# A change to a kernel

A Trainium2 kernel in raw Bass. Each change is traced through the code before it is run; then its result is given, and at the end why.

## The inputs

The reference program's inputs, by name, type and shape:

~~~text
x: float32 [32, 64, 128]
ctx_1024: float32 [32, 64, 128]
L0_xattn_Wq: float32 [128, 128]
L0_xattn_Wk: float32 [128, 128]
L0_xattn_Wv: float32 [128, 128]
L0_xattn_Wo: float32 [128, 128]
L0_ffn_gate_w: float32 [8, 128]
L0_ffn_experts_gate_up: float32 [8, 352, 128]
L0_ffn_experts_down: float32 [8, 128, 176]
L0_ffn_shared_gate_w: float32 [352, 128]
L0_ffn_shared_up_w: float32 [352, 128]
L0_ffn_shared_down_w: float32 [128, 352]
L0_ffn_shared_expert_gate_w: float32 [1, 128]
L1_xattn_Wq: float32 [128, 128]
L1_xattn_bq: float32 [128]
L1_xattn_Wk: float32 [128, 128]
L1_xattn_bk: float32 [128]
L1_xattn_Wv: float32 [128, 128]
L1_xattn_bv: float32 [128]
L1_ffn_w1: float32 [128, 512]
L1_ffn_b1: float32 [512]
L1_ffn_w2: float32 [512, 128]
L1_ffn_b2: float32 [128]
~~~

## The kernel

This version passes the check below. Parts that the changes do not touch are left out, as marked.

~~~python
from contextlib import ExitStack
import numpy as np
import concourse.bass as bass
from concourse import mybir
F32 = mybir.dt.float32
F32R = mybir.dt.float32r
I32 = mybir.dt.int32
ALU = mybir.AluOpType
ACT = mybir.ActivationFunctionType
AX_X = mybir.AxisListType.X
P = 128
BATCH, SEQ = 32, 64
NT = BATCH * SEQ // P
NPAIR = NT // 2
PW = 2 * P
HEADS, HD = 16, 8
NEXP, TOPK = 8, 2
INTER = 176
SHARED = 352
UNITS = NEXP + SHARED // INTER
UW = 2 * INTER
HC = -(-UNITS * INTER // P)
HPAD = HC * P
FF = 512
FC = FF // P
EPS = 1e-5
SCALE0 = HD ** -0.5
REPEAT0 = 3
QUANT = 256.0
KNOT = 64
W_Q0, W_K0, W_K1, W_Q1, W_V, W_UP = 0, 128, 256, 384, 512, 768
W_DOWN = W_UP + FF
W_GATE = W_DOWN + FF
W_EARLY = W_UP
NGATE = 10
W_COLS = W_GATE + NGATE
C_ID, C_WO, C_BV, C_MASK, C_TRI, C_ONES = 0, 128, 256, 384, 388, 452
C_BQ = C_ONES + 64
C_BK, C_B1 = C_BQ + 1, C_BQ + 2
C_COLS = C_B1 + FC + 1
WARM_UP = 7
ROUTE_STEPS = 14
def pair(g):
    return bass.ds(g * PW, PW)
def one(t):
    return bass.ds(t, 1)
def after(step, n):
    return not isinstance(step, int) or step >= n
def inside(step, n):
    return not isinstance(step, int) or 0 <= step < n
def steps(eng, first, lo, hi, stop, step, unroll=2):
    for k in range(first, lo):
        step(k, k % 2, k // 2)
    with eng.Fori(lo // unroll, hi // unroll) as r:
        for i in range(unroll):
            step(r * unroll + i, i % 2, r * (unroll // 2) + i // 2)
    for k in range(hi, stop):
        step(k, k % 2, k // 2)
def values_bank(t):
    return 2 if isinstance(t, int) and t == NT - 1 else 6
def bank_of(i, u):
    return (i * UNITS + u) % 4
def scores_bank(t):
    return 4 if isinstance(t, int) and t == 1 else 0
class Steps:
    def __init__(self, eng, sem, base=0):
        self.eng, self.sem, self.n = eng, sem, base
    def did(self, ins):
        ins.then_inc(self.sem, 1)
        self.n = self.n + 1
    def wait(self):
        self.eng.wait_ge(self.sem, self.n)
def two_layers(nc, x_d, ctx_d, w_d, gu_d, down_d, const_d, out_d):
    with ExitStack() as ctx:
        def sb(name, shape, dt=F32):
            return ctx.enter_context(nc.sbuf_tensor(name, shape, dt))
        def sem(name):
            return ctx.enter_context(nc.semaphore(name))
        x = sb("x", [P, NT, P])
        const = sb("const", [P, C_COLS])
        w_hi = sb("w_hi", [P, W_COLS], F32R)
        w_lo = sb("w_lo", [P, W_COLS], F32R)
        gu_hi = sb("gu_hi", [P, UNITS * UW], F32R)
        gu_lo = sb("gu_lo", [P, UNITS * UW], F32R)
        down_hi = sb("down_hi", [P, HC * P], F32R)
        down_lo = sb("down_lo", [P, HC * P], F32R)
        k1T = sb("k1T", [P, NT * P])
        v1 = sb("v1", [P, NT, P])
# ... lines 89 to 97 left out
        AR = 2 * HC * PW
        arena_r = sb("arena_r", [P, AR], F32R)
        AF = 20864
        arena_f = sb("arena_f", [P, AF])
        def carve(arena, sizes):
            at, out = 0, []
            for n in sizes:
                out.append(arena[:, at:at + n])
                at += n
            assert at <= arena.shape[1]
            return out
        (k0T, q0T, v0dup, gu_raw, down_raw, kexp_, q_st_, vblk_, prob_, probT_, rden, oT_, ctxT_) = carve(
            arena_f, [NT * P, NT * P, 2 * NT * P, UNITS * UW, HC * P, 2 * 512, 2 * P, 2 * 512, 2 * 1024,
                      2 * 1024, P, 2 * P, 2 * PW])
        v0dup = v0dup.rearrange("p (b f) -> p b f", f=P)
# ... lines 113 to 123 left out
        rowmax = sb("rowmax", [P, 2, 4, 4])
        hT_hi, hT_lo = (a.rearrange("p (c n) -> p c n", c=HC) for a in carve(arena_r, [HC * PW] * 2))
        hid_, act_, yT, lgT = carve(arena_f, [2 * HPAD, 2 * 2 * INTER, PW, PW])
        hid = hid_.rearrange("p (s n) -> p s n", s=2)
        silu = act_.rearrange("p (s n) -> p s n", s=4)
# ... lines 129 to 160 left out
        ps = ctx.enter_context(nc.psum_tensor("ps", [P, 8, 512], F32))
        S = {}
# ... lines 163 to 175 left out
        """.split():
            S[name] = sem(name)
        def hold(eng, name, value):
            eng.wait_ge(S[name], value)
            eng.sem_inc(S["held"], 1)
        def split3(pe, out, w, m_hi, m_lo, n=P, first=True):
            pe.matmul(out, w_hi[:, w:w + n], m_hi, start=first, stop=False)
            pe.matmul(out, w_lo[:, w:w + n], m_hi, start=False, stop=False)
            return pe.matmul(out, w_hi[:, w:w + n], m_lo, start=False, stop=True)
# ... lines 185 to 205 left out
        def _(pe):
# ... lines 207 to 243 left out
            def scores(t, s):
                pe.wait_ge(S["k_staged"], t + 1)
                pe.wait_ge(S["q_staged"], t + 1)
                for h4 in range(4):
                    if h4 % 2 == 0 and after(t, 2):
                        pe.wait_ge(S["diff_ready"], 2 * (t - 1 if after(t, 3) else 0) + h4 // 2 + 1)
                    rows = slice(32 * h4, 32 * h4 + 32)
                    for b in range(2):
                        mm = pe.matmul(ps[b * SEQ:(b + 1) * SEQ, scores_bank(t) + h4, 0:256],
                                       q_st[rows, s, b * SEQ:(b + 1) * SEQ],
                                       kexp_[rows, (2 * s + b) * 256:(2 * s + b + 1) * 256], start=True, stop=True)
                    if h4 % 2 == 1:
                        mm.then_inc(S["scores_done"], 1)
            def turn(t, s):
                pe.wait_ge(S["exp_done"], t + 1)
                for half in range(2):
                    if after(t, 1):
                        pe.wait_ge(S["probT_kept"], 2 * t - 1 + half)
                    for c in range(4):
                        cc = 4 * half + c
                        mm = pe.transpose(ps[:, 4 + half, c * P:(c + 1) * P],
                                          prob[:, s, cc * P:(cc + 1) * P], ident)
                    mm.then_inc(S["probT_done"], 1)
            def values(t, s):
                pe.wait_ge(S["probT_kept"], 2 * t + 2)
                pe.wait_ge(S["vblk_staged"], 2 * t + 2)
                bank = values_bank(t)
                if after(t, 1) and bank == 6:
                    pe.wait_ge(S["oT_ready"], t)
                for b in range(2):
                    q = slice(b * SEQ, (b + 1) * SEQ)
                    for kind in range(2):
                        for par in range(2):
                            for j in range(4):
                                w = vblk[:, s, b, 2 * j + par] if kind == 0 else ones32[:, par]
                                at = kind * P + b * SEQ
                                mm = pe.matmul(ps[32 * j:32 * j + 32, bank, at:at + SEQ], w,
                                               probT[:, s, 2 * j + par, q], start=(par == 0), stop=(par == 1))
                mm.then_inc(S["pv_done"], 1)
            def out_proj(t, s):
                pe.wait_ge(S["oT_ready"], t + 1)
                if after(t, 1):
                    pe.wait_ge(S["x1_ready"], t)
                pe.matmul(ps[:, 7, 0:P], oT[:, s], woT, start=True, stop=True).then_inc(S["wo_done"], 1)
            def attend(t, s, _):
                scores(t, s)
                turn(t - 1, 1 - s)
                values(t - 2, s)
                if inside(t - 3, NT):
                    out_proj(t - 3, 1 - s)
# ... lines 294 to 304 left out
            values(0, 0)
            steps(pe, 3, 4, NT, NT, attend, 4)
            def route_turn(g, s, bank=7):
                pe.wait_ge(S["gxn_ready"], g + 1)
                if after(g, 1):
                    pe.wait_ge(S["gl_diff"], 2 * g)
                    if after(g, 4):
                        pe.wait_ge(S["x2_ready"], 2 * (g - 3))
                for i in range(2):
                    mm = pe.transpose(ps[:, bank, i * P:(i + 1) * P], xn[:, s, i, :], ident)
                mm.then_inc(S["gxT_done"], 1)
            def route_logits(g, s, bank=7):
                pe.wait_ge(S["gxT_hi"], g + 1)
                pe.wait_ge(S["gxT_lo"], g + 1)
                split3(pe, ps[0:NGATE, bank, PW:2 * PW], W_GATE, xT_hi[:, s], xT_lo[:, s], NGATE).then_inc(S["glT_done"], 1)
            def route_back(g, bank=7):
                hold(pe, "glT_kept", g + 1)
                for i in range(2):
                    mm = pe.transpose(ps[:, bank, i * 16:i * 16 + NGATE], lgT[0:NGATE, i * P:(i + 1) * P],
                                      const[0:NGATE, C_ID:C_ID + NGATE])
                mm.then_inc(S["gl_done"], 1)
            def unit(t, s, i, u):
                n = t * UNITS + u
                if after(t, 1) or u >= 4:
                    pe.wait_ge(S["hid_ready"], n - 3)
                for k, (a, b) in enumerate(((xT_hi, gu_hi), (xT_hi, gu_lo), (xT_lo, gu_hi))):
                    mm = pe.matmul(ps[:, bank_of(i, u), 0:UW], a[:, s, i * P:(i + 1) * P], b[:, u * UW:(u + 1) * UW],
                                   start=(k == 0), stop=(k == 2))
                mm.then_inc(S["unit_done"], 1)
            def hid_turn(t, i, q, bank=None):
                if q == 0:
                    pe.wait_ge(S["hid_ready"], (t + 1) * UNITS)
                m = t * 4 + q
                if bank is None:
                    bank = 4 + q % 2
                    if after(t, 1) or q >= 2:
                        pe.wait_ge(S["hT_lo_ready"], m - 1)
                for c in range(4 * q, min(4 * q + 4, HC)):
                    mm = pe.transpose(ps[:, bank, (c % 4) * P:(c % 4 + 1) * P], hid[:, i, c * P:(c + 1) * P], ident)
                mm.then_inc(S["hT_done"], 1)
            def down(g, chunks=range(HC)):
                pe.wait_ge(S["hT_lo_ready"], (g + 1) * 8)
                pe.wait_ge(S["hT_hi_ready"], (g + 1) * 8)
                if after(g, 1):
                    pe.wait_ge(S["yT_kept"], g)
                for c in chunks:
                    cols = slice(c * P, (c + 1) * P)
                    o = ps[:, 6, 0:PW]
                    pe.matmul(o, down_hi[:, cols], hT_hi[:, c], start=(c == 0), stop=False)
                    pe.matmul(o, down_lo[:, cols], hT_hi[:, c], start=False, stop=False)
                    mm = pe.matmul(o, down_hi[:, cols], hT_lo[:, c], start=False, stop=(c == HC - 1))
                if c == HC - 1:
                    mm.then_inc(S["down_done"], 1)
            def down_back(g, bank=7):
                pe.wait_ge(S["yT_kept"], g + 1)
                for i in range(2):
                    mm = pe.transpose(ps[:, bank, PW + i * P:PW + (i + 1) * P], yT[:, i * P:(i + 1) * P], ident)
                mm.then_inc(S["y_done"], 1)
            def moe(g, s, _):
                last = not inside(g + 1, NPAIR)
                for u in range(UNITS):
                    if u == 2 and not after(g, 1):
                        out_proj(NT - 1, 1)
                        pe.wait_ge(S["gl_diff"], 2)
                    unit(g * 2, s, 0, u)
                    if u % 2 == 1 and u < 9 and after(g, 1):
                        hid_turn(g * 2 - 1, 1, u // 2)
                    if u == 3 and not after(g, 1):
                        pe.wait_ge(S["x1_ready"], NT)
                        route_turn(g + 1, 1 - s)
                    if u == 1 and not last and after(g, 1):
                        route_turn(g + 1, 1 - s)
                    if u == 5 and not last:
                        route_logits(g + 1, 1 - s)
                if after(g, 1):
                    down(g - 1, range(3))
                if not last:
                    route_back(g + 1)
                if after(g, 1):
                    down(g - 1, range(3, 9))
                if after(g, 2):
                    if not last:
                        pe.wait_ge(S["gl_diff"], 2 * g + 4)
                    down_back(g - 2)
                if after(g, 1):
                    down(g - 1, range(9, HC))
                for u in range(UNITS):
                    unit(g * 2 + 1, s, 1, u)
                    if u % 2 == 1 and u < 9:
                        hid_turn(g * 2, 0, u // 2)
                    if u == 2 and last:
                        pe.wait_ge(S["x2_ready"], 2 * (g - 1))
                        down_back(g - 1)
            pe.wait_ge(S["w_hi_ready"], 2)
            pe.wait_ge(S["w_lo_ready"], 2)
# ... lines 400 to 408 left out
            pe.wait_ge(S["w_low"], 2 * NT)
            steps(pe, 0, 2, NPAIR - 2, NPAIR, moe)
            def q1_turn(g, s):
                pe.wait_ge(S["axn_ready"], g + 1)
                if after(g, 1):
                    pe.wait_ge(S["axT_lo"], g)
                for i in range(2):
                    mm = pe.transpose(ps[:, 0, i * P:(i + 1) * P], xn[:, s, i, :], ident)
                mm.then_inc(S["axT_done"], 1)
            def q1_proj(g, s):
                pe.wait_ge(S["axT_hi"], g + 1)
                pe.wait_ge(S["axT_lo"], g + 1)
                if after(g, 1):
                    pe.wait_ge(S["aq_kept"], g)
                split3(pe, ps[:, 7, 0:PW], W_Q1, xT_hi[:, s], xT_lo[:, s]).then_inc(S["aq_done"], 1)
            def scores1(g, s):
                pe.wait_ge(S["aq_kept"], g + 1)
                pe.wait_ge(S["ak_staged"], g + 1)
                if after(g, 2):
                    pe.wait_ge(S["adiff"], g - 1)
                for i in range(2):
                    for b in range(2):
                        tok = slice(i * P + b * SEQ, i * P + (b + 1) * SEQ)
                        mm = pe.matmul(ps[b * SEQ:(b + 1) * SEQ, 2 + s, i * SEQ:(i + 1) * SEQ],
                                       q1T[:, s, tok], k1s[:, s, tok], start=True, stop=True)
                mm.then_inc(S["as_done"], 1)
            def p1_turn(g, s):
                pe.wait_ge(S["aexp_done"], g + 1)
                if after(g, 1):
                    pe.wait_ge(S["apT_kept"], g)
                for i in range(2):
                    mm = pe.transpose(ps[:, 4, i * P:(i + 1) * P], pblk[:, s, i], ident)
                mm.then_inc(S["apT_done"], 1)
            def values1(g, s):
                pe.wait_ge(S["apT_kept"], g + 1)
                if after(g, 2):
                    pe.wait_ge(S["x3_ready"], 2 * (g - 1))
                for i in range(2):
                    mm = pe.matmul(ps[:, 5 + s, i * P:(i + 1) * P], p1T[:, s, i], v1[:, g * 2 + i], start=True, stop=True)
                mm.then_inc(S["ao_done"], 1)
            def keep_warm(n, bank):
                for _ in range(n):
                    pe.matmul(ps[:, bank, 0:PW], w_hi[:, 0:P], w_hi[:, 0:PW], start=True, stop=True)
            def attend1(g, s, _):
                if inside(g + 1, NPAIR):
                    scores1(g + 1, 1 - s)
                if inside(g + 2, NPAIR):
                    q1_turn(g + 2, s)
                if inside(g, NPAIR):
                    p1_turn(g, s)
                keep_warm(4, 1)
                if inside(g + 2, NPAIR):
                    q1_proj(g + 2, s)
                if inside(g, NPAIR):
                    values1(g, s)
                keep_warm(4, 1)
            hid_turn(NT - 1, 1, 0)
            hid_turn(NT - 1, 1, 1)
            hid_turn(NT - 1, 1, 2, bank=2)
            hid_turn(NT - 1, 1, 3, bank=3)
            q1_turn(0, 0)
            pe.wait_ge(S["x2_ready"], NT - 2)
            q1_proj(0, 0)
            down(NPAIR - 1, range(HC // 2))
            pe.wait_ge(S["hT_lo_ready"], NPAIR * 8)
            scores1(0, 0)
            q1_turn(1, 1)
            down(NPAIR - 1, range(HC // 2, HC))
            q1_proj(1, 1)
            down_back(NPAIR - 1, 6)
            steps(pe, 0, 2, NPAIR - 2, NPAIR - 2, attend1)
            def ff_turn(g, s):
                pe.wait_ge(S["fxn_ready"], g + 1)
                if after(g, 1):
                    pe.wait_ge(S["fxT_hi"], g)
                    pe.wait_ge(S["fxT_lo"], g)
                for i in range(2):
                    mm = pe.transpose(ps[:, 7, i * P:(i + 1) * P], xn[:, s, i, :], ident)
                mm.then_inc(S["fxT_done"], 1)
            def ff_up(g, s):
                pe.wait_ge(S["fxT_hi"], g + 1)
                pe.wait_ge(S["fxT_lo"], g + 1)
                if after(g, 2):
                    pe.wait_ge(S["n_ready"], 4 * (g - 1))
                for c in range(FC):
                    split3(pe, ps[:, 2 * s + c // 2, (c % 2) * PW:(c % 2 + 1) * PW], W_UP + c * P,
                           xT_hi[:, s], xT_lo[:, s]).then_inc(S["up_done"], 1)
            def ff_down(g, s):
                pe.wait_ge(S["yq_hi_ready"], g + 1)
                pe.wait_ge(S["yq_lo_ready"], g + 1)
                if not after(g, 2):
                    pe.wait_ge(S["x3_ready"], NT)
                pe.wait_ge(S["oq_int"], g + 1)
                pe.wait_ge(S["x4_ready"], 2 * g + 2)
                for c in range(FC):
                    w = W_DOWN + c * P
                    o = ps[:, 5 + s, 0:PW]
                    pe.matmul(o, w_hi[:, w:w + P], yq_hi[:, s, c], start=(c == 0), stop=False)
                    pe.matmul(o, w_lo[:, w:w + P], yq_hi[:, s, c], start=False, stop=False)
                    mm = pe.matmul(o, w_hi[:, w:w + P], yq_lo[:, s, c], start=False, stop=(c == FC - 1))
                mm.then_inc(S["fd_done"], 1)
            def ff_back(g, s):
                pe.wait_ge(S["oq_ready"], g + 1)
                for i in range(2):
                    mm = pe.transpose(ps[:, 5 + s, PW + i * P:PW + (i + 1) * P], oq[:, s, i * P:(i + 1) * P], ident)
                mm.then_inc(S["fo_done"], 1)
            def feed(g, s, _):
                if inside(g + 2, NPAIR):
                    ff_turn(g + 2, s)
                    ff_up(g + 2, s)
                if inside(g - 2, NPAIR):
                    ff_back(g - 2, s)
                keep_warm(8, 4)
                if inside(g - 1, NPAIR):
                    ff_down(g - 1, 1 - s)
# ... lines 524 to 535 left out
            values1(NPAIR - 1, 1)
            steps(pe, 0, 2, NPAIR - 2, NPAIR + 2, feed)
        @block.scalar
        def _(act):
# ... lines 540 to 545 left out
            act.wait_ge(S["w_in"], 16)
            act.copy(w_hi[:, 0:W_EARLY], wraw[:, 0:W_EARLY]).then_inc(S["w_hi_ready"], 1)
            def context_high(g, s, half):
                act.wait_ge(S[f"ctx_in{s}"], 16 * (half + 1))
                if after(g, 2):
                    act.wait_ge(S["v_done"], 2 * (g - 1))
                src = ctxT[:, s].rearrange("p (b n) -> p b n", b=4).unsqueeze(2).broadcast_to([P, 4, 2, SEQ])
                act.copy(ctx_hi[:, s], src).then_inc(S["ctx_hi_ready"], 1)
            def keep_projections(g, s, half):
                if inside(g + 1, NPAIR):
                    context_high(g + 1, 1 - s, half + s)
                act.wait_ge(S["xT_done"], g + 1)
                act.copy(xT_hi[:, s], ps[:, 0, 0:PW]).then_inc(S["xT_hi_ready"], 1)
                act.wait_ge(S["k0_done"], g + 1)
                act.copy(k0T[:, pair(g)], ps[:, 2, 0:PW]).then_inc(S["k0_kept"], 1)
                act.wait_ge(S["k1_done"], g + 1)
                act.activation(k1T[:, pair(g)], ps[:, 3, 0:PW], ACT.Identity,
                               bias=const[:, C_BK:C_BK + 1]).then_inc(S["k1_kept"], 1)
                for i in range(2):
                    act.wait_ge(S["v_done"], 2 * g + i + 1)
                    src = ps[:, 4 + 2 * s + i, :].rearrange("p (b n) -> p b n", b=2)[:, :, 0:P]
                    act.copy(v0dup[:, bass.ds(g * 4 + 2 * i, 2), :], src).then_inc(S["v0_kept"], 1)
                act.wait_ge(S["q_done"], g + 1)
                act.copy(q0T[:, pair(g)], ps[:, 1, 0:PW]).then_inc(S["q_kept"], 1)
            context_high(0, 0, 0)
            act.wait_ge(S["const_in"], 16)
            keep_projections(0, 0, 0)
            act.wait_ge(S["w_rest_in"], 16)
            act.copy(w_hi[:, W_EARLY:W_COLS], wraw[:, W_EARLY:W_COLS]).then_inc(S["w_hi_ready"], 1)
            steps(act, 1, 2, NPAIR - 2, NPAIR, keep_projections)
            def keep_turned(t, s):
                for half in range(2):
                    act.wait_ge(S["probT_done"], 2 * t + half + 1)
                    if half == 0 and after(t, 2):
                        act.wait_ge(S["pv_done"], t - 1)
                    act.copy(probT[:, s, 4 * half:4 * half + 4].rearrange("p c n -> p (c n)"),
                             ps[:, 4 + half, :]).then_inc(S["probT_kept"], 1)
            def exps(t, s):
                act.wait_ge(S["diff_ready"], 2 * t + 2)
                act.activation(prob[:, s], prob[:, s], ACT.Exp, scale=SCALE0).then_inc(S["exp_done"], 1)
            def split_high(t):
                n, m = UNITS * UW // NT, HC * P // NT
                act.copy(gu_hi[:, bass.ds(t * n, n)], gu_raw[:, bass.ds(t * n, n)])
                act.copy(down_hi[:, bass.ds(t * m, m)], down_raw[:, bass.ds(t * m, m)]).then_inc(S["w_high"], 1)
            def stage_q(t, s):
                if after(t, 2):
                    act.wait_ge(S["scores_done"], 2 * (t - 1))
                act.copy(q_st[:, s], q0T[:, bass.ds(t * P, P)]).then_inc(S["q_staged"], 1)
            act.wait_ge(S["q_kept"], NPAIR + 1)
            stage_q(0, 0)
# ... lines 596 to 598 left out
            def attend(t, s, _):
                if not after(t, 3) and after(t, 2):
                    keep_turned(0, 0)
                if inside(t - 1, NT) and after(t, 2):
                    keep_turned(t - 1, 1 - s)
                if inside(t + 2, NT):
                    stage_q(t + 2, s)
                if inside(t, NT):
                    exps(t, s)
                if inside(t, NT):
                    split_high(t)
            steps(act, 0, 4, NT - 4, NT, attend, 4)
            def route_high(g, s, bank=7):
                act.wait_ge(S["gxT_done"], g + 1)
                act.copy(xT_hi[:, s], ps[:, bank, 0:PW]).then_inc(S["gxT_hi"], 1)
            def route_keep(g, bank=7):
                act.wait_ge(S["glT_done"], g + 1)
                act.copy(lgT[0:NGATE, :], ps[0:NGATE, bank, PW:2 * PW]).then_inc(S["glT_kept"], 1)
            def route_exp(g):
                act.wait_ge(S["gl_diff"], 2 * g + 2)
                act.activation(ge[:, :, 0:10], gd[:, :, 0:10], ACT.Exp).then_inc(S["gexp_done"], 1)
                act.activation(gl[:, :, 6], gd[:, :, 0], ACT.Silu)
            def silus(t, i, u):
                n = t * UNITS + u
                act.wait_ge(S["unit_done"], n + 1)
                if after(t, 1) or u >= 4:
                    act.wait_ge(S["hid_ready"], n - 3)
                b = bank_of(i, u)
                act.activation(silu[:, b], ps[:, b, 0:INTER], ACT.Silu).then_inc(S["silu_done"], 1)
            def keep_high(t, i, q, bank=None):
                act.wait_ge(S["hT_done"], t * 4 + q + 1)
                b = 4 + q % 2 if bank is None else bank
                n = min(4, HC - 4 * q)
                act.copy(hT_hi[:, 4 * q:4 * q + n, i * P:(i + 1) * P],
                         ps[:, b, 0:n * P].rearrange("p (c n) -> p c n", c=n)).then_inc(S["hT_hi_ready"], 1)
            def keep_y(g):
                act.wait_ge(S["down_done"], g + 1)
                act.copy(yT, ps[:, 6, 0:PW]).then_inc(S["yT_kept"], 1)
            def moe(g, s, _):
                last = not inside(g + 1, NPAIR)
                for u in range(UNITS):
                    silus(g * 2, 0, u)
                    if u % 2 == 1 and u < 9 and after(g, 1):
                        keep_high(g * 2 - 1, 1, u // 2)
                    if u == (2 if after(g, 1) else 4) and not last:
                        route_high(g + 1, 1 - s)
                    if u == 8 and not last:
                        route_keep(g + 1)
                if not last:
                    route_exp(g + 1)
                for u in range(UNITS):
                    silus(g * 2 + 1, 1, u)
                    if u == 0 and after(g, 1):
                        keep_y(g - 1)
                    if u % 2 == 1 and u < 9:
                        keep_high(g * 2, 0, u // 2)
            route_high(0, 0, 3)
            attend(NT, 0, NT // 2)
            act.wait_ge(S["vblk_staged"], 2 * NT)
            route_keep(0, 3)
            route_exp(0)
            steps(act, 0, 2, NPAIR - 2, NPAIR, moe)
            def q1_high(g, s):
                act.wait_ge(S["axT_done"], g + 1)
                act.copy(xT_hi[:, s], ps[:, 0, 0:PW]).then_inc(S["axT_hi"], 1)
            def q1_keep(g, s):
                act.wait_ge(S["aq_done"], g + 1)
                act.activation(q1T[:, s], ps[:, 7, 0:PW], ACT.Identity,
                               bias=const[:, C_BQ:C_BQ + 1]).then_inc(S["aq_kept"], 1)
            def exps1(g, s):
                act.wait_ge(S["adiff"], g + 1)
                act.wait_ge(S["pblk_zero"], 1)
                for b in range(2):
                    rows = slice(b * SEQ, (b + 1) * SEQ)
                    e = act.activation(pblk[rows, s, :, b * SEQ:(b + 1) * SEQ], pdiff[rows, s], ACT.Exp)
                e.then_inc(S["aexp_done"], 1)
            def keep_p1T(g, s):
                act.wait_ge(S["apT_done"], g + 1)
                act.copy(p1T[:, s].rearrange("p t k -> p (t k)"), ps[:, 4, 0:PW]).then_inc(S["apT_kept"], 1)
            def attend1(g, s, _):
                if inside(g + 2, NPAIR):
                    q1_high(g + 2, s)
                if inside(g, NPAIR):
                    keep_p1T(g, s)
                if inside(g + 1, NPAIR):
                    exps1(g + 1, 1 - s)
                if inside(g + 2, NPAIR):
                    q1_keep(g + 2, s)
            keep_high(NT - 1, 1, 0)
            keep_high(NT - 1, 1, 1)
            keep_high(NT - 1, 1, 2, bank=2)
            keep_high(NT - 1, 1, 3, bank=3)
            q1_high(0, 0)
            q1_keep(0, 0)
            q1_high(1, 1)
            exps1(0, 0)
            q1_keep(1, 1)
            keep_y(NPAIR - 1)
            steps(act, 0, 2, NPAIR - 2, NPAIR - 2, attend1)
            act.wait_ge(S["b_scaled"], 1)
            def ff_high(g, s):
                act.wait_ge(S["fxT_done"], g + 1)
                act.copy(xT_hi[:, s], ps[:, 7, 0:PW]).then_inc(S["fxT_hi"], 1)
            def ff_n(g, s):
                for c in range(FC):
                    if c % 2 == 0:
                        act.wait_ge(S["up_done"], g * 4 + c + 2)
                    if c == 0 and after(g, 2):
                        act.wait_ge(S["frac_ready"], g - 1)
                    act.activation(n_i[:, s, c * PW:(c + 1) * PW], ps[:, 2 * s + c // 2, (c % 2) * PW:(c % 2 + 1) * PW],
                                   ACT.Identity, bias=b_q[:, c:c + 1], scale=QUANT).then_inc(S["n_ready"], 1)
            def ff_gelu(g, s):
                act.wait_ge(S["base_ready"], g + 1)
                if after(g, 2):
                    act.wait_ge(S["y_ready"], g - 1)
                act.activation(g_lo[:, s], base_i[:, s], ACT.Gelu, scale=1 / QUANT).then_inc(S["glo_done"], 1)
                act.activation(g_hi[:, s], base_i[:, s], ACT.Gelu, scale=1 / QUANT,
                               bias=quarter[:]).then_inc(S["ghi_done"], 1)
            def ff_yhigh(g, s):
                act.wait_ge(S["y_ready"], g + 1)
                if after(g, 2):
                    act.wait_ge(S["fd_done"], g - 1)
                act.copy(yq_hi[:, s].rearrange("p c n -> p (c n)"), y_i[:, s]).then_inc(S["yq_hi_ready"], 1)
            def ff_out(g, s):
                act.wait_ge(S["fd_done"], g + 1)
                act.wait_ge(S["fo_done"], g + 1)
                act.activation(oq_i[:, s], ps[:, 5 + s, 0:PW], ACT.Identity,
                               bias=b_q[:, FC:FC + 1]).then_inc(S["oq_int"], 1)
                act.wait_ge(S["oq_int"], g + 3)
                act.activation(oq[:, s], oq_i[:, s], ACT.Copy, scale=1 / QUANT).then_inc(S["oq_ready"], 1)
# ... lines 729 to 746 left out
            ff_n(1, 1)
            steps(act, 0, 2, NPAIR - 2, NPAIR + 2, feed)
        @block.vector
        def _(dve):
# ... lines 751 to 756 left out
            def split_weights_low(cols, n):
                dve.wait_ge(S["w_hi_ready"], n)
                dve.tensor_tensor(w_lo[:, cols], wraw[:, cols], w_hi[:, cols].bitcast(F32),
                                  ALU.subtract).then_inc(S["w_lo_ready"], 1)
            def pair_stats(g, norm):
                for i in range(2):
                    dve.bn_stats(moments[:, i], x[:, g * 2 + i, :]).then_inc(S[f"moments{norm}"], 1)
                hold(dve, f"rstd{norm}", g + 1)
                hold(dve, f"moments{norm}", 2 * g + 2)
                for i in range(2):
                    dve.bn_aggr(meanvar[:, i], moments[:, i]).then_inc(S[f"stats{norm}"], 1)
            def normalise(g, s, ready, rstd_name):
                dve.wait_ge(S[rstd_name], g + 2)
                for i in range(2):
                    t = g * 2 + i
                    n = dve.tensor_scalar(xn[:, s, i], x[:, t, :], mean[:, one(t)], rstd[:, one(t)],
                                          ALU.subtract, ALU.mult)
                n.then_inc(S[ready], 1)
            def low_part(out, src, high, done):
                return dve.tensor_tensor(out, src, high.bitcast(F32), ALU.subtract).then_inc(S[done], 1)
            def keep_projections(g, s, _):
# ... lines 778 to 786 left out
                if inside(g + 2, NPAIR):
                    pair_stats(g + 2, 0)
                if inside(g, NPAIR):
                    keep_values(g, s)
            def keep_values(g, s):
                for i in range(2):
                    dve.wait_ge(S["v0_kept"], 2 * g + i + 5)
                    for b in range(2):
                        rows = slice(b * SEQ, (b + 1) * SEQ)
                        o = dve.tensor_tensor(v1[rows, g * 2 + i, :],
                                              ps[rows, 4 + 2 * s + i, b * PW + P:(b + 1) * PW],
                                              bv_rows[rows], ALU.add)
                    o.then_inc(S["v1_kept"], 1)
# ... lines 800 to 809 left out
            def maxima(t, s, half):
                dve.wait_ge(S["scores_done"], 2 * t + half + 1)
                b = scores_bank(t) + 2 * half
                sc = ps[:, b:b + 2, 0:256].rearrange("p a (j k) -> p a j k", k=SEQ)
                dve.tensor_reduce(rowmax[:, s, 2 * half:2 * half + 2], sc, AX_X, ALU.max).then_inc(S["rowmax_ready"], 1)
            def diffs(t, s, half):
                dve.wait_ge(S["rowmax_ready"], 2 * t + half + 1)
                if after(t, 2) and half == 0:
                    dve.wait_ge(S["probT_done"], 2 * t - 2)
                b = scores_bank(t) + 2 * half
                sc = ps[:, b:b + 2, 0:256].rearrange("p a (j k) -> p a j k", k=SEQ)
                m = rowmax[:, s, 2 * half:2 * half + 2].unsqueeze(3).broadcast_to([P, 2, 4, SEQ])
                d = prob[:, s, half * 512:(half + 1) * 512].rearrange("p (a j k) -> p a j k", a=2, j=4)
                dve.tensor_tensor(d, sc, m, ALU.subtract).then_inc(S["diff_ready"], 1)
            def add_x(t):
                dve.wait_ge(S["wo_done"], t + 1)
                dve.tensor_tensor(x[:, t, :], ps[:, 7, 0:P], x[:, t, :], ALU.add).then_inc(S["x1_ready"], 1)
            def x_moments(t, i):
                hold(dve, "x1_ready", t + 1)
                dve.bn_stats(moments[:, i], x[:, t, :]).then_inc(S["moments1"], 1)
            def sums_inverted(t):
                dve.wait_ge(S["pv_done"], t + 1)
                dve.reciprocal(rden, ps[:, values_bank(t), P:2 * P]).then_inc(S["rden_ready"], 1)
            def x_meanvar(t, g, i):
                hold(dve, "rstd1", g + 1)
                hold(dve, "moments1", t + 1)
                dve.bn_aggr(meanvar[:, i], moments[:, i]).then_inc(S["stats1"], 1)
            def heads_out(t, s):
                dve.wait_ge(S["rden_ready"], t + 1)
                if after(t, 2):
                    dve.wait_ge(S["wo_done"], t - 1)
                dve.scalar_tensor_tensor(out=oT[:, s], in0=ps[:, values_bank(t), 0:P], scalar=float(REPEAT0),
                                         in1=rden, op0=ALU.mult, op1=ALU.mult).then_inc(S["oT_ready"], 1)
# ... lines 843 to 859 left out
            def route_low(g, s, bank=7):
                dve.wait_ge(S["gxT_hi"], g + 1)
                low_part(xT_lo[:, s], ps[:, bank, 0:PW], xT_hi[:, s], "gxT_lo")
            def route_diff(g, bank=7):
                own.n = g * ROUTE_STEPS
                dve.wait_ge(S["gl_done"], g + 1)
                lg = ps[:, bank, 0:32].rearrange("p (t n) -> p t n", t=2)
                own.did(dve.tensor_reduce(gl[:, :, 0], lg[:, :, 0:NEXP], AX_X, ALU.max))
                dve.tensor_scalar(gd[:, :, 8:10], lg[:, :, 8:10], -1.0, None, ALU.mult).then_inc(S["gl_diff"], 1)
                own.wait()
                dve.tensor_tensor(gd[:, :, 0:NEXP], lg[:, :, 0:NEXP],
                                  gl[:, :, 0:1].broadcast_to([P, 2, NEXP]), ALU.subtract).then_inc(S["gl_diff"], 1)
# ... lines 872 to 897 left out
            def products(t, s, i, u):
                dve.wait_ge(S["silu_done"], t * UNITS + u + 1)
                if u == 0 and after(t, 2):
                    dve.wait_ge(S["hT_done"], (t - 1) * 4)
                dve.scalar_tensor_tensor(out=hid[:, i, u * INTER:(u + 1) * INTER], in0=silu[:, bank_of(i, u)],
                                         scalar=wexp[:, s, i, u:u + 1], in1=ps[:, bank_of(i, u), INTER:UW],
                                         op0=ALU.mult, op1=ALU.mult).then_inc(S["hid_ready"], 1)
            def keep_low(t, i, q, bank=None):
                dve.wait_ge(S["hT_hi_ready"], t * 4 + q + 1)
                b = 4 + q % 2 if bank is None else bank
                n = min(4, HC - 4 * q)
                dve.tensor_tensor(hT_lo[:, 4 * q:4 * q + n, i * P:(i + 1) * P],
                                  ps[:, b, 0:n * P].rearrange("p (c n) -> p c n", c=n),
                                  hT_hi[:, 4 * q:4 * q + n, i * P:(i + 1) * P].bitcast(F32),
                                  ALU.subtract).then_inc(S["hT_lo_ready"], 1)
            def add_y(g, bank=7):
                dve.wait_ge(S["y_done"], g + 1)
                for i in range(2):
                    t = g * 2 + i
                    dve.tensor_tensor(x[:, t, :], ps[:, bank, PW + i * P:PW + (i + 1) * P], x[:, t, :],
                                      ALU.add).then_inc(S["x2_ready"], 1)
            def moe(g, s, _):
                for u in range(UNITS):
                    products(g * 2, s, 0, u)
                    if u % 2 == 1 and u < 9 and after(g, 1):
                        keep_low(g * 2 - 1, 1, u // 2)
                    if u == (2 if after(g, 1) else 4) and inside(g + 1, NPAIR):
                        route_low(g + 1, 1 - s)
                    if u in (4, 6) and not after(g, 1):
                        i = u // 2 - 2
                        x_moments(NT - 2 + i, i)
                        x_meanvar(NT - 2 + i, NPAIR - 1, i)
                if inside(g + 1, NPAIR):
                    route_diff(g + 1)
                    route_weights(g + 1, 1 - s)
                if after(g, 2):
                    add_y(g - 2)
                    hold(dve, "x2_ready", 2 * (g - 1))
                    pair_stats(g - 2, 2)
                for u in range(UNITS):
                    products(g * 2 + 1, s, 1, u)
                    if u % 2 == 1 and u < 9:
                        keep_low(g * 2, 0, u // 2)
                    if u == 6 and not inside(g + 1, NPAIR):
                        add_y(g - 1)
            add_x(NT - 4)
            x_moments(NT - 4, 0)
# ... lines 945 to 962 left out
            route_weights(0, 0)
            steps(dve, 0, 2, NPAIR - 2, NPAIR, moe)
            def q1_low(g, s):
                dve.wait_ge(S["axT_hi"], g + 1)
                if after(g, 2):
                    dve.wait_ge(S["aq_done"], g - 1)
                low_part(xT_lo[:, s], ps[:, 0, 0:PW], xT_hi[:, s], "axT_lo")
            def diffs1(g, s):
                dve.wait_ge(S["as_done"], g + 1)
                sc = ps[:, 2 + s, 0:2 * SEQ].rearrange("p (t k) -> p t k", t=2)
                dve.tensor_reduce(stat1[:, s, 0, :], sc, AX_X, ALU.max).then_inc(S["amax"], 1)
                dve.wait_ge(S["amax"], g + 1)
                dve.tensor_tensor(pdiff[:, s], sc, stat1[:, s, 0, :].unsqueeze(2).broadcast_to([P, 2, SEQ]),
                                  ALU.subtract).then_inc(S["adiff"], 1)
            def sums1(g, s):
                dve.wait_ge(S["aexp_done"], g + 1)
                dve.tensor_reduce(stat1[:, s, 1, :], pblk[:, s], AX_X, ALU.add).then_inc(S["astat"], 1)
                dve.wait_ge(S["astat"], 2 * g + 1)
                dve.reciprocal(stat1[:, s, 2, :], stat1[:, s, 1, :]).then_inc(S["astat"], 1)
                dve.wait_ge(S["astat"], 2 * g + 2)
            def add_v(g, s):
                dve.wait_ge(S["ao_done"], g + 1)
                for i in range(2):
                    t = g * 2 + i
                    dve.scalar_tensor_tensor(out=x[:, t, :], in0=ps[:, 5 + s, i * P:(i + 1) * P],
                                             scalar=stat1[:, s, 2, i:i + 1], in1=x[:, t, :],
                                             op0=ALU.mult, op1=ALU.add).then_inc(S["x3_ready"], 1)
                hold(dve, "x3_ready", 2 * g + 2)
                pair_stats(g, 3)
            dve.memset(pblk_, 0.0).then_inc(S["pblk_zero"], 1)
            def attend1(g, s, _):
                if inside(g + 1, NPAIR):
                    diffs1(g + 1, 1 - s)
                if inside(g, NPAIR):
                    sums1(g, s)
                if inside(g + 2, NPAIR):
                    q1_low(g + 2, s)
                if inside(g - 1, NPAIR):
                    add_v(g - 1, 1 - s)
            keep_low(NT - 1, 1, 0)
            keep_low(NT - 1, 1, 1)
            keep_low(NT - 1, 1, 2, bank=2)
            keep_low(NT - 1, 1, 3, bank=3)
            q1_low(0, 0)
            hold(dve, "x2_ready", NT - 2)
            pair_stats(NPAIR - 2, 2)
            diffs1(0, 0)
            q1_low(1, 1)
            add_y(NPAIR - 1, 6)
            attend1(0, 0, 0)
            hold(dve, "x2_ready", NT)
            pair_stats(NPAIR - 1, 2)
            steps(dve, 1, 2, NPAIR - 2, NPAIR - 2, attend1)
            def ff_low(g, s):
                dve.wait_ge(S["fxT_hi"], g + 1)
                low_part(xT_lo[:, s], ps[:, 7, 0:PW], xT_hi[:, s], "fxT_lo")
            def ff_knots(g, s):
                dve.wait_ge(S["n_ready"], 4 * g + 4)
                if after(g, 2):
                    dve.wait_ge(S["ghi_done"], g - 1)
                dve.tensor_scalar(base_i[:, s], n_i[:, s], -KNOT, None, ALU.bitwise_and).then_inc(S["base_ready"], 1)
                dve.tensor_scalar(frac_i[:, s], n_i[:, s], KNOT - 1, None, ALU.bitwise_and).then_inc(S["frac_ready"], 1)
            def ff_rise(g, s):
                dve.wait_ge(S["slope_ready"], g + 1)
                dve.scalar_tensor_tensor(out=g_hi[:, s], in0=frac_i[:, s], scalar=QUANT / KNOT, in1=g_hi[:, s],
                                         op0=ALU.mult, op1=ALU.mult).then_inc(S["rise_ready"], 1)
            def ff_y(g, s):
                dve.wait_ge(S["rise_ready"], g + 1)
                if after(g, 2):
                    dve.wait_ge(S["yq_lo_ready"], g - 1)
                dve.scalar_tensor_tensor(out=y_i[:, s], in0=g_lo[:, s], scalar=QUANT, in1=g_hi[:, s],
                                         op0=ALU.mult, op1=ALU.add).then_inc(S["y_ready"], 1)
            def ff_ylow(g, s):
                dve.wait_ge(S["yq_hi_ready"], g + 1)
                dve.tensor_tensor(yq_lo[:, s].rearrange("p c n -> p (c n)"), y_i[:, s],
                                  yq_hi[:, s].rearrange("p c n -> p (c n)").bitcast(F32),
                                  ALU.subtract).then_inc(S["yq_lo_ready"], 1)
            def ff_add(g, s):
                dve.wait_ge(S["fo_done"], g + 3)
                for i in range(2):
                    t = g * 2 + i
                    dve.tensor_tensor(x[:, t, :], ps[:, 5 + s, PW + i * P:PW + (i + 1) * P], x[:, t, :],
                                      ALU.add).then_inc(S["x4_ready"], 1)
# ... lines 1046 to 1058 left out
            ff_low(0, 0)
            attend1(NPAIR - 2, 0, NPAIR // 2 - 1)
            ff_knots(0, 0)
            ff_low(1, 1)
            attend1(NPAIR - 1, 1, NPAIR // 2 - 1)
            feed(0, 0, 0)
            attend1(NPAIR, 0, NPAIR // 2)
            steps(dve, 1, 2, NPAIR - 2, NPAIR + 2, feed)
        @block.gpsimd
        def _(pool):
            pool.wait_ge(S["consts_set"], 1)
            pool.sem_inc(S["rstd0"], 1)
            def free_meanvar(norm):
                pool.wait_ge(S[f"rstd{norm - 1}"], NPAIR + 1)
                pool.sem_inc(S[f"rstd{norm}"], 1)
            def rstds(g, norm):
                hold(pool, f"stats{norm}", 2 * g + 2)
                cols = bass.ds(g * 2, 2)
                pool.tensor_copy(mean[:, cols], meanvar[:, :, 0]).then_inc(S[f"veps{norm}"], 1)
                pool.tensor_scalar(veps[:], meanvar[:, :, 1], EPS, 1.0, ALU.add, ALU.mult).then_inc(S[f"veps{norm}"], 1)
                hold(pool, f"veps{norm}", 2 * g + 2)
                pool.tensor_tensor(rstd[:, cols], veps[:], minus_half[:], ALU.pow).then_inc(S[f"rstd{norm}"], 1)
            def context_low(g, s):
                hold(pool, "ctx_hi_ready", g + 1)
                src = ctxT[:, s].rearrange("p (b n) -> p b n", b=4).unsqueeze(2).broadcast_to([P, 4, 2, SEQ])
                pool.tensor_tensor(ctx_lo[:, s], src, ctx_hi[:, s].bitcast(F32), ALU.subtract).then_inc(S["ctx_lo_ready"], 1)
            def centre_and_scale(g, s, norm, ready):
                hold(pool, f"rstd{norm}", g + 2)
                cols = bass.ds(g * 2, 2)
                shape = [P, 2, P]
                pool.tensor_tensor(xn[:, s], x[:, cols, :], mean[:, cols].unsqueeze(2).broadcast_to(shape),
                                   ALU.subtract).then_inc(S[f"centred{norm}"], 1)
                hold(pool, f"centred{norm}", g + 1)
                pool.tensor_tensor(xn[:, s], xn[:, s], rstd[:, cols].unsqueeze(2).broadcast_to(shape),
                                   ALU.mult).then_inc(S[ready], 1)
# ... lines 1094 to 1096 left out
            def project(g, s, _):
                if inside(g + 1, NPAIR):
                    context_low(g + 1, 1 - s)
                if inside(g + 2, NPAIR):
                    rstds(g + 2, 0)
            steps(pool, 0, 2, NPAIR - 2, NPAIR, project)
            pool.memset(vblk_, 0.0).then_inc(S["vblk_zero"], 1)
            pool.wait_ge(S["vblk_zero"], 1)
            def stage_k(t, s, half):
                hold(pool, "k0_kept", half + 2)
                if after(t, 2):
                    hold(pool, "scores_done", 2 * (t - 1))
                src = k0T[:, bass.ds(t * P, P)].rearrange("p (b k) -> p b k", b=2)
                msk = const[:, C_MASK:C_MASK + 4]
                pool.tensor_tensor(kexp[:, s], src.unsqueeze(2).broadcast_to([P, 2, 4, SEQ]),
                                   msk.unsqueeze(1).unsqueeze(3).broadcast_to([P, 2, 4, SEQ]),
                                   ALU.mult).then_inc(S["k_staged"], 1)
# ... lines 1114 to 1124 left out
            def split_low(t):
                n, m = UNITS * UW // NT, HC * P // NT
                hold(pool, "w_high", t + 1)
                pool.tensor_tensor(gu_lo[:, bass.ds(t * n, n)], gu_raw[:, bass.ds(t * n, n)],
                                   gu_hi[:, bass.ds(t * n, n)].bitcast(F32), ALU.subtract).then_inc(S["w_low"], 1)
                pool.tensor_tensor(down_lo[:, bass.ds(t * m, m)], down_raw[:, bass.ds(t * m, m)],
                                   down_hi[:, bass.ds(t * m, m)].bitcast(F32), ALU.subtract).then_inc(S["w_low"], 1)
            def attend(t, s, half):
                if inside(t, NT):
                    stage_k(t, s, half)
                if s == 1 and inside(half - 3, NPAIR):
                    rstds(half - 3, 1)
                if inside(t - 1, NT):
                    stage_v(t - 1, 1 - s)
                if inside(t - 2, NT):
                    split_low(t - 2)
# ... lines 1141 to 1146 left out
            def stage_k1(g, s):
                if after(g, 2):
                    hold(pool, "as_done", g - 1)
                pool.tensor_copy(k1s[:, s], k1T[:, pair(g)]).then_inc(S["ak_staged"], 1)
            def norms(g, s, _):
                if inside(g + 2, NPAIR):
                    hold(pool, "gxT_done", g + 1)
                    centre_and_scale(g + 2, s, 1, "gxn_ready")
                if inside(g - 2, NPAIR):
                    rstds(g - 2, 2)
# ... lines 1157 to 1163 left out
            rstds(NPAIR - 2, 2)
            def attend1(g, s, _):
                hold(pool, "axT_done", g - 1)
                centre_and_scale(g, s, 2, "axn_ready")
                stage_k1(g, s)
                if inside(g - 4, NPAIR):
                    rstds(g - 4, 3)
# ... lines 1171 to 1175 left out
            def ff_slope(g, s):
                pool.wait_ge(S["glo_done"], g + 1)
                pool.wait_ge(S["ghi_done"], g + 1)
                pool.tensor_tensor(g_hi[:, s], g_hi[:, s], g_lo[:, s], ALU.subtract).then_inc(S["slope_ready"], 1)
            def feed(g, s, _):
                if inside(g, NPAIR):
                    if after(g, 2):
                        hold(pool, "fxT_done", g - 1)
                    centre_and_scale(g, s, 3, "fxn_ready")
                if inside(g - 2, NPAIR):
                    ff_slope(g - 2, s)
# ... lines 1187 to 1196 left out
def kernel(**inputs):
# ... lines 1198 to 1200 left out
    def tokens_on_partitions(v):
        return v.reshape(NT, P, P).transpose(1, 0, 2)
    def chunks(v):
        return v.reshape(-1, P, v.shape[1]).transpose(1, 0, 2).reshape(P, -1)
    gate = np.concatenate([a["L0_ffn_gate_w"], a["L0_ffn_shared_expert_gate_w"],
# ... lines 1206 to 1210 left out
    down = np.concatenate([a["L0_ffn_experts_down"].transpose(0, 2, 1).reshape(NEXP * INTER, P),
                           a["L0_ffn_shared_down_w"].T, np.zeros((HPAD - UNITS * INTER, P), np.float32)])
# ... lines 1213 to 1226 left out
    args = [nc.dram_tensor(k, v.shape, F32, kind="ExternalInput").ap() for k, v in arrays.items()]
    out = nc.dram_tensor("out_0", (P, NT, P), F32, kind="ExternalOutput").ap()
# ... lines 1229 to 1232 left out
~~~

## The check

Each version is built for the chip and then run in the instruction-level simulator with its race detector on. The run must end, and the outputs must be finite and agree with the reference within bounds. A version can fail by a data race, a semaphore race, a deadlock, NaN or inf, wrong values, a read of memory that it has not written, or a refusal by the build. The simulator fills memory that was never written with NaN and refuses most reads of bytes that still belong to an earlier tile.

## Change 1, to the kernel above

~~~diff
--- before.py
+++ after.py
@@ -38,6 +38,8 @@
 C_BQ = C_ONES + 64
 C_BK, C_B1 = C_BQ + 1, C_BQ + 2
 C_COLS = C_B1 + FC + 1
+DN = (3,7,10,12)
+WA, WB = 12, 8
 WARM_UP = 7
 ROUTE_STEPS = 14
 def pair(g):
@@ -342,14 +344,14 @@
                 for c in range(4 * q, min(4 * q + 4, HC)):
                     mm = pe.transpose(ps[:, bank, (c % 4) * P:(c % 4 + 1) * P], hid[:, i, c * P:(c + 1) * P], ident)
                 mm.then_inc(S["hT_done"], 1)
-            def down(g, chunks=range(HC)):
+            def down(g, chunks, bank=6):
                 pe.wait_ge(S["hT_lo_ready"], (g + 1) * 8)
                 pe.wait_ge(S["hT_hi_ready"], (g + 1) * 8)
                 if after(g, 1):
                     pe.wait_ge(S["yT_kept"], g)
                 for c in chunks:
                     cols = slice(c * P, (c + 1) * P)
-                    o = ps[:, 6, 0:PW]
+                    o = ps[:, bank, 0:PW]
                     pe.matmul(o, down_hi[:, cols], hT_hi[:, c], start=(c == 0), stop=False)
                     pe.matmul(o, down_lo[:, cols], hT_hi[:, c], start=False, stop=False)
                     mm = pe.matmul(o, down_hi[:, cols], hT_lo[:, c], start=False, stop=(c == HC - 1))
@@ -448,7 +450,7 @@
                 mm.then_inc(S["ao_done"], 1)
             def keep_warm(n, bank):
                 for _ in range(n):
-                    pe.matmul(ps[:, bank, 0:PW], w_hi[:, 0:P], w_hi[:, 0:PW], start=True, stop=True)
+                    pe.matmul(ps[:, bank, PW:2 * PW], w_hi[:, 0:P], w_hi[:, 0:PW], start=True, stop=True)
             def attend1(g, s, _):
                 if inside(g + 1, NPAIR):
                     scores1(g + 1, 1 - s)
@@ -456,27 +458,39 @@
                     q1_turn(g + 2, s)
                 if inside(g, NPAIR):
                     p1_turn(g, s)
-                keep_warm(4, 1)
+                if not after(g, 1):
+                    down(NPAIR - 1, range(DN[2], DN[3]), 1)
+                elif not after(g, 2):
+                    down_back(NPAIR - 1, 1)
+                    keep_warm(4, 7)
+                else:
+                    keep_warm(4, 7)
                 if inside(g + 2, NPAIR):
                     q1_proj(g + 2, s)
                 if inside(g, NPAIR):
                     values1(g, s)
-                keep_warm(4, 1)
+                if not after(g, 1):
+                    down(NPAIR - 1, range(DN[3], HC), 1)
+                else:
+                    keep_warm(4, 7)
+            keep_warm(WA, 7)
             hid_turn(NT - 1, 1, 0)
             hid_turn(NT - 1, 1, 1)
             hid_turn(NT - 1, 1, 2, bank=2)
             hid_turn(NT - 1, 1, 3, bank=3)
             q1_turn(0, 0)
+            keep_warm(WB, 7)
+            down(NPAIR - 1, range(DN[0]), 1)
             pe.wait_ge(S["x2_ready"], NT - 2)
             q1_proj(0, 0)
-            down(NPAIR - 1, range(HC // 2))
-            pe.wait_ge(S["hT_lo_ready"], NPAIR * 8)
+            down(NPAIR - 1, range(DN[0], DN[1]), 1)
             scores1(0, 0)
             q1_turn(1, 1)
-            down(NPAIR - 1, range(HC // 2, HC))
+            down(NPAIR - 1, range(DN[1], DN[2]), 1)
             q1_proj(1, 1)
-            down_back(NPAIR - 1, 6)
-            steps(pe, 0, 2, NPAIR - 2, NPAIR - 2, attend1)
+            attend1(0, 0, 0)
+            attend1(1, 1, 0)
+            steps(pe, 2, 2, NPAIR - 2, NPAIR - 2, attend1)
             def ff_turn(g, s):
                 pe.wait_ge(S["fxn_ready"], g + 1)
                 if after(g, 1):
@@ -631,9 +645,9 @@
                 n = min(4, HC - 4 * q)
                 act.copy(hT_hi[:, 4 * q:4 * q + n, i * P:(i + 1) * P],
                          ps[:, b, 0:n * P].rearrange("p (c n) -> p c n", c=n)).then_inc(S["hT_hi_ready"], 1)
-            def keep_y(g):
+            def keep_y(g, bank=6):
                 act.wait_ge(S["down_done"], g + 1)
-                act.copy(yT, ps[:, 6, 0:PW]).then_inc(S["yT_kept"], 1)
+                act.copy(yT, ps[:, bank, 0:PW]).then_inc(S["yT_kept"], 1)
             def moe(g, s, _):
                 last = not inside(g + 1, NPAIR)
                 for u in range(UNITS):
@@ -693,8 +707,10 @@
             q1_high(1, 1)
             exps1(0, 0)
             q1_keep(1, 1)
-            keep_y(NPAIR - 1)
-            steps(act, 0, 2, NPAIR - 2, NPAIR - 2, attend1)
+            attend1(0, 0, 0)
+            keep_y(NPAIR - 1, 1)
+            attend1(1, 1, 0)
+            steps(act, 2, 2, NPAIR - 2, NPAIR - 2, attend1)
             act.wait_ge(S["b_scaled"], 1)
             def ff_high(g, s):
                 act.wait_ge(S["fxT_done"], g + 1)
@@ -997,21 +1013,22 @@
                     sums1(g, s)
                 if inside(g + 2, NPAIR):
                     q1_low(g + 2, s)
+                if after(g, 1) and not after(g, 2):
+                    add_y(NPAIR - 1, 1)
+                    hold(dve, "x2_ready", NT)
+                    pair_stats(NPAIR - 1, 2)
                 if inside(g - 1, NPAIR):
                     add_v(g - 1, 1 - s)
+            hold(dve, "x2_ready", NT - 2)
+            pair_stats(NPAIR - 2, 2)
             keep_low(NT - 1, 1, 0)
             keep_low(NT - 1, 1, 1)
             keep_low(NT - 1, 1, 2, bank=2)
             keep_low(NT - 1, 1, 3, bank=3)
             q1_low(0, 0)
-            hold(dve, "x2_ready", NT - 2)
-            pair_stats(NPAIR - 2, 2)
             diffs1(0, 0)
             q1_low(1, 1)
-            add_y(NPAIR - 1, 6)
             attend1(0, 0, 0)
-            hold(dve, "x2_ready", NT)
-            pair_stats(NPAIR - 1, 2)
             steps(dve, 1, 2, NPAIR - 2, NPAIR - 2, attend1)
             def ff_low(g, s):
                 dve.wait_ge(S["fxT_hi"], g + 1)
~~~

### Trace

1. Hunks in order. Constants: NT = 16, NPAIR = 8, UNITS = 10, HC = 14, PW = 256.
- Adds DN = (3,7,10,12), WA = 12, WB = 8.
- `down` takes a `bank`; moe calls stay on bank 6.
- `keep_warm` now writes columns 256:512.
- PE `attend1` and prologue: down(7) goes to bank 1 in chunks 0-2, 3-6, 7-9, 10-11, 12-13; down_back(7) goes to bank 1 columns 256:512; keep_warm moves from bank 1 to bank 7, with 12 and 8 new ones in the prologue; the `hT_lo_ready` wait for NPAIR*8 is removed; trips 0 and 1 are peeled.
- ScalarE `keep_y` takes a `bank`; keep_y(7, 1) sits between attend1(0) and attend1(1).
- VectorE: add_y(7, 1), the hold on `x2_ready` 16 and pair_stats(7, 2) move into attend1(1); pair_stats(6, 2) moves ahead of the four keep_low calls.

2. Who uses bank 7 after moe? `q1_proj` writes `ps[:, 7, 0:PW]`, ScalarE `q1_keep` reads it, and VectorE `add_y(g, bank=7)` reads `ps[:, bank, PW + i * P:PW + (i + 1) * P]`, columns 256:512. keep_warm(n, 7) now writes exactly `ps[:, 7, PW:2 * PW]`. The Trainium skill, "PSUM — Partial Sum Buffer", states that two engines on one bank and quadrant at once collide even at disjoint columns. All these accesses span 128 partitions, so each reader needs an ordering against each warm-up matmul.

3. `keep_warm(WA, 7)` against add_y(6). In the last moe trip, g = 7, PE at u = 2 of tile 15 runs `pe.wait_ge(S["x2_ready"], 2 * (g - 1))` (12) and down_back(6), raising `y_done` to 7. VectorE runs `if u == 6 and not inside(g + 1, NPAIR): add_y(g - 1)`, after products(15, u = 6) and before products(15, u = 7).
PE's waits between down_back(6) and keep_warm(WA): `unit` waits `hid_ready` ≥ n − 3, with n = 150 + u. The last is u = 9: n = 159, wait 156. products(t, u) raises `hid_ready` to 10t + u + 1, so 156 is products(15, u = 5). hid_turn(14, 0, 0) waits `hid_ready` 150. hid_turn(14, 0, q) waits `hT_lo_ready` ≥ 56 + q − 1, at most 58 at q = 3 (u = 7). keep_low(14, 0, q) gives 57 + q, so 58 is q = 1, issued at VectorE's u = 3.
Everything PE has observed from VectorE therefore precedes add_y(6). `keep_warm` holds no wait. In the old code the first bank-7 write here was q1_proj(0), behind `pe.wait_ge(S["x2_ready"], NT - 2)`; 14 is the count after add_y(6). That wait still stands, but after both new keep_warm calls. The twelve matmuls overwrite bytes 1024-2047 of bank 7, the transposed y of pair 6, with no order to add_y(6)'s two reads of the same bytes. This is an unordered write and read, inherent in the semaphore graph.

4. `keep_warm(WB, 7)`. It follows hid_turn(15, 1, 0), which waits `hid_ready` ≥ (15 + 1)·10 = 160, products(15, u = 9). That is three VectorE instructions behind add_y(6). The order rests on VectorE's queue rather than on add_y's own semaphore `x2_ready`; the Trainium skill calls that queue strict FIFO. This is far weaker as a suspicion than step 3 and is met later.

5. keep_warm(4, 7) inside attend1 against q1_keep. Trip g = 2, last call: q1_proj(4) raises `aq_done` to 5, values1(2) follows, then keep_warm(4, 7). ScalarE q1_keep(4) waits only `aq_done` 5 and reads bank 7 columns 0:256. values1 waits `apT_kept` 3 and `x3_ready` 2; keep_p1T(2) precedes q1_keep(4) in ScalarE's attend1(2), so these do not cover it. A PE write and a ScalarE read share bank 7 unordered, at disjoint columns: a bank conflict, on trips 1 to 5. The mid-trip call is covered: scores1(g + 1) waits `aq_kept` ≥ g + 2, the read of q1_proj(g + 1), and q1_proj(g + 2) has not been issued.

6. The removed wait. `pe.wait_ge(S["hT_lo_ready"], NPAIR * 8)` guarded scores1(0)'s write to bank 2 against keep_low(15, 1, 2, bank=2). Each down(7, ...) opens with `hT_lo_ready` and `hT_hi_ready` ≥ (7 + 1)·8 = 64, and two such calls precede scores1(0, 0). Banks 2 and 3 are free by then.

7. Bank 1 for down(7). Its last moe user: bank_of(1, u) = (10 + u) % 4 = 1 at u = 3 and 7. products(15, u = 7) gives `hid_ready` 158, and hid_turn(15, 1, 0) waits 160 on that same semaphore; the silu read precedes it through `silu_done`. The accumulation group opens with `start=(c == 0)` and ends at c = 13 at the end of attend1(0). Between chunks PE writes banks 7, 2, 0, 3, 4 and 5 only, so no start flag clears bank 1. The ranges 0-3, 3-7, 7-10, 10-12, 12-14 cover all 14 chunks once, and `down_done` rises to 8 once.

8. down_back(7, 1) and yT. keep_y(7, 1) waits `down_done` 8 and writes yT; down_back(6), the earlier reader of yT, is a PE instruction long before the matmul that raises `down_done`. down_back(7, 1) waits `yT_kept` 8, so the ScalarE read of bank 1 is done before the transposes. add_y(7, 1) waits `y_done` 8. ff_up(0, 0) later writes banks 0-1; ff_turn(0) needs `fxn_ready`, which descends from pair_stats(0, 3) in add_v(0), issued after `hold(dve, "x2_ready", NT)`. That closes bank 1, provided the omitted lines add no earlier writer.

9. Deadlock in the peeled trips? PE attend1(0) needs q1_high(2), keep_p1T(0) and q1_low(2), all ahead of keep_y(7) and add_y(7) on their engines. ScalarE then passes keep_y(7). PE attend1(1): scores1(2) needs `aq_kept` 3 from ScalarE attend1(0); p1_turn(1) needs exps1(1), also attend1(0); down_back needs keep_y, which precedes ScalarE attend1(1). q1_proj(3) needs q1_low(3), placed before add_y(7). VectorE's `steps(dve, 1, 2, ...)` runs g = 1 as an int, so the new branch fires once; in the loop `not after(g, 2)` is False. The GpSimd sequence around rstds(7, 2) is left out, so whether the later pair_stats(7, 2) fits it cannot be read. The loop slots for PE and ScalarE are unchanged: range(2, 2) is empty and Fori(1, 3) covers g = 2 to 5.

10. Moved pair_stats(6, 2). It holds `x2_ready` 14 (VectorE's own add_y(6)), then `rstd2` ≥ 7, raised by rstds(5, 2), which needs `stats2` 12 from pair_stats(5, 2) in moe(7). The printed GpSimd lines show no dependence on the keep_low calls behind it; the lines after `norms` are left out.

11. `feed` calls keep_warm(8, 4), now at columns 256:512 of bank 4. The bank is the same, and the printed readers of bank 4 in this phase (`keep_p1T`) read 0:256. Operands are unchanged and 256 columns fit the bank half.

12. Weighing. The first fault in program order is step 3: twelve matmuls write the bytes of bank 7 that add_y(6) reads, and the highest wait PE has passed, `hid_ready` 156, lies before that read. The missing order is independent of schedule. Wrong values for pair 6 would be a consequence, but the race detector should report the access first. The bank conflict of step 5 comes later and is of the same class. No wait cycle shows in the printed lines. The forecast is a data race on PSUM bank 7.

Verdict before the run: it fails with a data race (chance of passing: 5 in 100).

### Result

The version failed with a data race.

~~~text
PsumBankConflict: PSUM bank conflict (core 0): DVE READ(ps) and the earlier PE WRITE(ps) both use PSUM bank 7, partitions 0-31, and nothing orders them: the earlier instruction is PE instruction #2040 and engine DVE is only synchronized with PE instructions through #2018.
Prior Instruction I-1949 :  PE Matmult out=[dt.float32@ps_set+3840:[[4096, 128], [1, 256]]] in=[dt.float32r@w_hi_set:[[1802, 128], [1, 256]], dt.float32r@w_hi_set:[[1802, 128], [1, 128]]] start_tensor_calc=True stop_tensor_calc=True tile_size=(128, 128) tile_position=(0, 0) 
Current Instruction I-5376 : DVE TensorTensor wait:S[y_done]>=7 out=[dt.float32@x_set+1536:[[2048, 128], [1, 128]]] in=[dt.float32@ps_set+3840:[[4096, 128], [1, 128]], dt.float32@x_set+1536:[[2048, 128], [1, 128]]] op=AluOpType.add  update:S[x2_ready]++1
~~~

## Trying a fix

Step 3 found it: DVE's `y_done` ≥ 7 instruction is add_y(6); PE #2040, offset 3840, is `keep_warm(WA, 7)`. PE must observe `x2_ready` 14 before those matmuls. Step 5's trailing call has the same slip; bank 4 is already ordered there through values1's `apT_kept` wait.

~~~diff
--- before.py
+++ after.py
@@ -473,5 +473,6 @@
                     down(NPAIR - 1, range(DN[3], HC), 1)
                 else:
-                    keep_warm(4, 7)
+                    keep_warm(4, 4)
+            pe.wait_ge(S["x2_ready"], NT - 2)
             keep_warm(WA, 7)
             hid_turn(NT - 1, 1, 0)
@@ -482,5 +483,4 @@
             keep_warm(WB, 7)
             down(NPAIR - 1, range(DN[0]), 1)
-            pe.wait_ge(S["x2_ready"], NT - 2)
             q1_proj(0, 0)
             down(NPAIR - 1, range(DN[0], DN[1]), 1)
~~~

The moved wait puts add_y(6)'s reads before every later bank 7 write; its producer needs only down_back(6), already issued, so no cycle arises. On bank 4, keep_p1T(g) has finished when values1(g) starts, and the next writer is PE itself. The remaining risk is a hidden fault: the late pair_stats(7, 2) against the left-out GpSimd order, or buffers sharing an arena with hT. Passing is more likely than not. Chance of passing: 64 in 100.

The patched version passed the check.

The run confirms the repair in the simulator (not run on a chip). It cures the fault: filler starts after `add_y(6)`, giving up its earlier start, while the mid-trip calls stay on bank 7. The move to bank 4 was not tested alone. "needs only `down_back(6)`" is false: products(15, u = 6) also precedes that add. "must observe" is too strong: a free bank would serve. The forecast's risks rested on left-out lines.

## Why change 1 failed

The deciding rule comes from the Trainium skill, "PSUM — Partial Sum Buffer": two engines on one bank and quadrant need a semaphore, whatever the columns. Before the change, `q1_proj(0, 0)` was the next bank 7 write, and the `x2_ready` wait stood directly ahead of it; the change put `keep_warm(WA, 7)` before that wait.

On a chip the result could be wrong (not run): in this order filler products replace pair 6's y before the add, and overlap raises `PSUM_COLLISION`.

The trace in hindsight. The trace's forecast was right, and step 3 decided it. One slip there: hid_turn(14, 0, 0) is issued at u = 1, before `down_back(6)` at u = 2, so its wait for `hid_ready` 150 is not among the waits between `down_back(6)` and the warm-up; the conclusion is unchanged.

Step 2's list of bank 7 users is incomplete: `ff_turn` also writes that bank later, and `ff_high` and `ff_low` read it.

Step 4 is false in "three VectorE instructions behind add_y(6)": products(15, u = 9) is the fourth, after products u = 7, keep_low(14, 0, 3) and products u = 8. Its doubt about queue order no longer matters in the patched version, where both prologue warm-ups follow the wait on `x2_ready` itself.

Step 5's conflict with `q1_keep` holds by the code but did not show in a run: the first run stopped earlier, and the patched version moves that call to bank 4.

Steps 8, 9 and 10 rested on left-out lines. The patched version keeps `down` on bank 1, the peeled trips and the moved `pair_stats` calls with no further wait, so its run settles their doubts in the simulator.

To carry over. When dummy matmuls are added or moved to another PSUM bank, treat them as real writes: check that every ScalarE or VectorE access to the same bank and quadrant, earlier or later, is ordered against them by semaphore waits, directly or through other instructions, and that they overwrite nothing still to be read.
